# A change to a kernel

A Trainium2 kernel in Tile for eight cores. Each change is traced through the code before it is run; then its result is given, and at the end why.

## The inputs

From the reference program:

~~~python
kernel_name = 'mk_seq_postln_d1_jaxref_r4_859797'
~~~

The reference program's inputs, by name, type and shape, before any split over the cores:

~~~text
L0_attn_x: bfloat16 [2, 1024, 512]
L0_attn_Wq: bfloat16 [512, 512]
L0_attn_bq: bfloat16 [512]
L0_attn_Wk: bfloat16 [128, 512]
L0_attn_bk: bfloat16 [128]
L0_attn_Wv: bfloat16 [128, 512]
L0_attn_bv: bfloat16 [128]
L0_attn_Wo: bfloat16 [512, 512]
L0_attn_bo: bfloat16 [512]
L0_ffn_gate_w: bfloat16 [1408, 512]
L0_ffn_up_w: bfloat16 [1408, 512]
L0_ffn_down_w: bfloat16 [512, 1408]
L0_ffn_gate_s: bfloat16 [1408]
L0_ffn_up_s: bfloat16 [1408]
L0_ffn_down_s: bfloat16 [512]
~~~

## The kernel

This version passes the check below. Parts that the changes do not touch are left out, as marked.

~~~python
from collections import deque
import numpy as np
import concourse.bass as bass
import concourse.tile as tile
from concourse import mybir
from concourse.libnrt import PhysicalAddress, get_dma_mask_from_physical, logical_to_physical_core_id
F32 = mybir.dt.float32
BF = mybir.dt.bfloat16
FH = mybir.dt.float16
U32 = mybir.dt.uint32
I32 = mybir.dt.int32
AF = mybir.ActivationFunctionType
OP = mybir.AluOpType
AX = mybir.AxisListType
P = 128
D = 512
INTER = 1408
NI = INTER // P
SEQ = 1024
QW = 0.4
def input_shard_spec():
    return {"L0_attn_x": ("core_a", None, None)}
def _tables():
    inv = 1.0 / 10000.0 ** (np.arange(0, 16, 2, dtype=np.float32) / np.float32(16))
    ang = np.arange(SEQ, dtype=np.float32)[:, None] * inv[None, :].astype(np.float32)
    c = np.concatenate([np.cos(ang), np.cos(ang)], -1)
    s = np.concatenate([-np.sin(ang), np.sin(ang)], -1)
    cs = np.stack([c, s], 1).astype(np.float32)
    return np.ascontiguousarray(cs.reshape(8, P, 32).transpose(1, 0, 2))
def kernel(tc, ins, outs):
# ... lines 31 to 36 left out
    with ExitStack() as es, nc.allow_low_precision(reason="bf16 and fp16 operands"), nc.allow_non_contiguous_dma(reason="broadcast rows"):
        con = es.enter_context(tc.sbuf_pool(name="con", bufs=1))
        wk = es.enter_context(tc.sbuf_pool(name="wk", bufs=2))
        pp = es.enter_context(tc.sbuf_pool(name="pp", bufs=8))
        ps_s = es.enter_context(tc.psum_pool(name="ps_s", bufs=1))
        ps_o = es.enter_context(tc.psum_pool(name="ps_o", bufs=2))
        ps_m = es.enter_context(tc.psum_pool(name="ps_m", bufs=2))
        wkT = con.tile([P, 4, 128], BF, name="wkT")
        wkn = con.tile([P, D], BF, name="wkn")
        wvn = con.tile([P, D], BF, name="wvn")
        wvT = con.tile([P, 4, 128], BF, name="wvT")
        wqT = [con.tile([P, 4, 256], BF, name=f"wqT{h}") for h in range(2)]
        woT = con.tile([P, 4, D], BF, name="woT")
        gT = con.tile([P, 4, INTER], BF, name="gT")
        uT = con.tile([P, 4, INTER], BF, name="uT")
        dT = con.tile([P, NI, D], BF, name="dT")
        xT0 = [con.tile([P, 4, 256], BF, name=f"xT0{j}") for j in range(2)]
        xT1 = con.tile([P, 4, 512], BF, name="xT1")
        xoT = [con.tile([P, 4, P], BF, name=f"xoT{t}") for t in range(2)]
        xown = [con.tile([P, D], BF, name=f"xown{t}") for t in range(2)]
        xob = [con.tile([P, D], BF, name=f"xob{t}") for t in range(2)]
        csq = con.tile([P, 2, 2, 16], F32, name="csq")
        cs = con.tile([P, 8, 2, 16], F32, name="cs")
        idh = con.tile([P, P], FH, name="idh")
        idb = con.tile([P, P], BF, name="idb")
        brow = con.tile([P, 768], BF, name="brow")
        bo_b = con.tile([P, D], BF, name="bo_b")
        zero = con.tile([P, P], BF, name="zero")
        ones = con.tile([P, P], BF, name="ones")
        warm = con.tile([P, 512], BF, name="warm")
        gs_b = con.tile([P, INTER], BF, name="gs_b")
        us_b = con.tile([P, INTER], BF, name="us_b")
        qB = con.tile([P, 256], F32, name="qB")
        ds_b = con.tile([P, D], BF, name="ds_b")
        dsh = con.tile([P, D], BF, name="dsh")
        Kn = [con.tile([P, 4, 2, 4, 32], FH, name=f"Kn{u}") for u in range(2)]
        Vn = [con.tile([P, 4, 8, 32], BF, name=f"Vn{u}") for u in range(2)]
        Qn = [con.tile([P, 2, 4, 4, 32], FH, name=f"Qn{t}") for t in range(2)]
        Qt = [con.tile([P, 2, 4, 32], FH, name=f"Qt{t}") for t in range(2)]
        KT = [con.tile([P, 2, 256], FH, name=f"KT{u}") for u in range(4)]
        QT = [[con.tile([P, 4, P], FH, name=f"QT{t}{g}") for g in range(2)] for t in range(2)]
        SUM = con.tile([P, 2, 2, 16], F32, name="SUM")
        onat = [con.tile([P, D], BF, name=f"onat{t}") for t in range(2)]
        n2 = [con.tile([P, 32], F32, name=f"n2_{t}") for t in range(2)]
        top = [con.tile([P, 1], F32, name=f"top_{t}") for t in range(2)]
        oh = [con.tile([P, 32], F32, name=f"oh_{t}") for t in range(2)]
        noh = [con.tile([P, 32], F32, name=f"noh_{t}") for t in range(2)]
        otop = [con.tile([P, D], BF, name=f"otop{t}") for t in range(2)]
        gath = [con.tile([P, 7, D], BF, name=f"gath{t}") for t in range(2)]
        x1c = [con.tile([P, D], BF, name=f"x1c{t}") for t in range(2)]
        z20 = con.tile([P, D], F32, name="z20")
        oT1 = con.tile([P, 4, P], BF, name="oT1")
        eps = con.tile([P, 1], F32, name="eps")
        mhalf = con.tile([P, 1], F32, name="mhalf")
        okb = con.tile([P, 2, 32], BF, name="okb")
        flag = con.tile([1, 1], I32, name="flag")
        res = [con.tile([P, D], BF, name=f"res{t}") for t in range(2)]
# ... lines 94 to 130 left out
        junk = wk.tile([P, 1], BF, name="junk")
        nc.scalar.activation(junk[:], warm[:, 0:1], AF.Exp)
        now = [-900.0]
        dve_end = [900.0]
        class Dve:
            def __getattr__(self, name):
                op = getattr(nc.vector, name)
                def call(*a, **k):
                    src = a[1] if len(a) > 1 and hasattr(a[1], "dtype") else a[0]
                    n = 1
                    for d in src.shape[1:]:
                        n *= d
                    fast = name == "tensor_copy" and src.dtype not in (F32, U32, I32)
                    dve_end[0] = max(dve_end[0], now[0] + 400) + n * (0.52 if fast else 1.05) + (200 if n <= 64 else 110)
                    return op(*a, **k)
                return call
        dve = Dve()
        def after_dve(more=0):
            return dve_end[0] + 250 + more
        cols = [0]
        def mm(out, lhsT, rhs, start, stop, **kw):
            n = 1
            for d in rhs.shape[1:]:
                n *= d
            cols[0] += n
            nc.tensor.matmul(out, lhsT=lhsT, rhs=rhs, start=start, stop=stop, **kw)
        def tr(out, in_, ident):
            cols[0] += P
            nc.tensor.transpose(out, in_, ident)
        def kv_mm(u, ps, h, tiles=(0, 1, 2, 3)):
            w = wkT if h == 0 else wvT
            for n, i in enumerate(tiles):
                xs = xT1[:, :, i * P : (i + 1) * P] if u else xT0[i // 2][:, :, (i % 2) * P : (i % 2 + 1) * P]
                for kt in range(4):
                    mm(ps[:, n, :], xs[:, kt, :], w[:, kt, :], kt == 0, False)
                mm(ps[:, n, :], ones[:], brow[:, 512 + h * 128 : 640 + h * 128], False, True)
        def v_copy(u, ps, eng):
            eng(Vn[u][:, :, :, 0:16], ps[:].rearrange("p t (h d) -> p t h d", d=16))
        def k_rope(u, ps, i0=0, n=4, between=None):
            kin = ps.rearrange("p t (h d) -> p t h d", d=16)
            ct = cs[:, 4 * u + i0 : 4 * u + i0 + n]
            t1 = wk.tile([P, 4, 8, 16], FH, name="t1")[:, 0:n]
            t2 = wk.tile([P, 4, 8, 16], FH, name="t2")[:, 0:n]
            dve.tensor_tensor(t2[:, :, :, 0:8], kin[:, :, :, 8:16], ct[:, :, 1, 0:8].unsqueeze(2).to_broadcast([P, n, 8, 8]), OP.mult)
            dve.tensor_tensor(t2[:, :, :, 8:16], kin[:, :, :, 0:8], ct[:, :, 1, 8:16].unsqueeze(2).to_broadcast([P, n, 8, 8]), OP.mult)
            dve.tensor_tensor(t1, kin, ct[:, :, 0].unsqueeze(2).to_broadcast([P, n, 8, 16]), OP.mult)
            if between:
                between()
            kout = Kn[u][:, i0 : i0 + n].rearrange("p t g j d -> p t (g j) d")[:, :, :, 0:16]
            dve.tensor_tensor(kout, t1, t2, OP.add)
        def k_tr(u, i0, pt):
            for i in range(2):
                for gg in range(2):
                    tr(pt[:, gg, i, :], Kn[u][:, i0 + i, gg].rearrange("p j d -> p (j d)"), idh[:])
        def k_copy(u, pt, eng):
            eng(KT[u][:].rearrange("p g (t k) -> p g t k", k=P), pt)
        def x_tr(t, pt):
            for kt in range(4):
                tr(pt[:, kt, :], xown[t][:, kt * P : (kt + 1) * P], idb[:])
            dve.tensor_copy(xoT[t][:], pt)
        def q_mm(t, gg, ps):
            for kt in range(4):
                mm(ps, xoT[t][:, kt, :], wqT[gg][:, kt, :], (kt == 0), False)
            mm(ps, ones[:], brow[:, gg * 256 : (gg + 1) * 256], False, True)
        def q_rope(t, gg, src):
            qin = src.rearrange("p (h d) -> p h d", d=16)
            t1 = wk.tile([P, 16, 16], FH, name="tq1")
            t2 = wk.tile([P, 16, 16], FH, name="tq2")
            dve.tensor_tensor(t2[:, :, 0:8], qin[:, :, 8:16], csq[:, t, 1, 0:8].unsqueeze(1).to_broadcast([P, 16, 8]), OP.mult)
            dve.tensor_tensor(t2[:, :, 8:16], qin[:, :, 0:8], csq[:, t, 1, 8:16].unsqueeze(1).to_broadcast([P, 16, 8]), OP.mult)
            dve.tensor_tensor(t1[:], qin, csq[:, t, 0].unsqueeze(1).to_broadcast([P, 16, 16]), OP.mult)
            a = t1[:].rearrange("p (j r) d -> p j r d", r=4)
            b = t2[:].rearrange("p (j r) d -> p j r d", r=4)
            o = Qn[t][:, gg].rearrange("p r j d -> p j r d")[:, :, :, 0:16]
            dve.tensor_tensor(o, a, b, OP.add)
        def qheads(t):
            return Qn[t][:].rearrange("p g r j d -> p (g r j) d")
        def q_norm(t, sq):
            dve.tensor_reduce(n2[t][:], sq[:], AX.X, OP.add)
            dve.tensor_reduce(top[t][:], n2[t][:], AX.X, OP.max)
        def q_shift(t):
            dve.tensor_reduce(top[t][:], n2[t][:], AX.X, OP.max)
            ohm = wk.tile([P, 32], F32, name="ohm")
            dve.tensor_scalar(ohm[:], n2[t][:], top[t][:], -30000.0, OP.is_ge, OP.mult)
            dve.scalar_tensor_tensor(qheads(t)[:, :, 16:17], n2[t][:].unsqueeze(2), -QW, ohm[:].unsqueeze(2), OP.mult, OP.add)
        def q_tr(t, gg, pt):
            for r in range(4):
                tr(pt[:, r, :], Qn[t][:, gg, r].rearrange("p j d -> p (j d)"), idh[:])
        def q_copy(t, gg, pt, eng):
            eng(QT[t][gg][:], pt)
        steps = [(0, 0, c) for c in range(4)] + [(0, 1, c) for c in range(8)] + [(0, 0, c) for c in range(4, 8)]
        steps += [(1, gg, c) for gg in range(2) for c in range(8)]
        def unit(m):
            return steps[m][0] * 2 + steps[m][1]
        def scores(m, h):
            t, gg, c = steps[m]
            s = ps_s.tile([P, 2, 512], F32, tag="sa" if h == 0 else "sb", name="pss")
            for i in range(2):
                j = 2 * h + i
                nc.tensor.matmul(
                    s[:, i, :],
                    lhsT=KT[c // 2][32 * j : 32 * j + 32, gg, (c % 2) * P : (c % 2 + 1) * P],
                    rhs=QT[t][gg][32 * j : 32 * j + 32].rearrange("p r q -> p (r q)"),
                    start=True, stop=True,
                )
            now[0] += 904
            e = pp.tile([P, 2, 512], BF, tag="e", name="e")
            nc.scalar.activation(e[:], s[:], AF.Exp, scale=0.25)
            return e
        qtt = con.tile([P, 2, 2, P], FH, name="qtt")
        mxt = con.tile([P, 2, 2], F32, name="mxt")
        qdone, locked = [0], [False]
        otile = {}
        obs = {}
        ready = [False, False]
        def get_o(m):
            if unit(m) not in otile:
                otile[unit(m)] = ps_o.tile([P, 512], F32, tag="o", name="pso")
            return otile[unit(m)]
        def pv(m, ea, eb):
            t, gg, c = steps[m]
            o = get_o(m)
            for j in range(4):
                e = ea if j < 2 else eb
                nc.tensor.matmul(
                    o[32 * j : 32 * j + 32, :],
                    lhsT=Vn[c // 4][:, c % 4, gg * 4 + j, :],
                    rhs=e[:, j % 2, :],
                    start=(c == 0), stop=(c == 7), tile_position=(0, 32 * j), skip_group_check=True,
                )
        def gen_kvq():
            pt = ps_m.tile([P, 4, P], BF, tag="m", name="psx1")
            x_tr(1, pt[:])
            yield 0
            pk1 = ps_m.tile([P, 4, 128], F32, tag="m", name="psk1")
# ... lines 266 to 268 left out
            k_rope(1, pk1[:])
            kdone = after_dve()
            yield 0
            ps = ps_m.tile([P, D], F32, tag="m", name="psq")
            q_mm(1, 0, ps[:, 0:256])
            yield 0
            q_mm(1, 1, ps[:, 256:512])
            q_rope(1, 0, ps[:, 0:256])
            yield min(kdone, 10500)
            pt = ps_m.tile([P, 2, 2, 2, P], FH, tag="m", name="pskt1")
            for i in range(2):
                k_tr(1, 2 * i, pt[:, i])
            for i in range(2):
                k_copy(2 + i, pt[:, i], dve.tensor_copy)
            kdone = after_dve()
            q_rope(1, 1, ps[:, 256:512])
            top_head(0)
            yield min(kdone, 14000)
            pv1 = ps_m.tile([P, 4, 128], F32, tag="m", name="psv1")
            kv_mm(1, pv1[:, 0:2], 1, (0, 1))
            yield 0
            kv_mm(1, pv1[:, 2:4], 1, (2, 3))
            v_copy(1, pv1, dve.tensor_copy)
            yield 0
        def gen_k0b():
            kv_mm(0, pv0[:, 2:4], 1, (2, 3))
            v_copy(0, pv0, dve.tensor_copy)
            yield 0
            ptb = ps_m.tile([P, 2, 2, P], FH, tag="m", name="pskt0b")
            k_tr(0, 2, ptb)
            k_copy(1, ptb[:], dve.tensor_copy)
            q_rope(0, 1, qB[:])
            qdone[0] = after_dve()
            yield 0
        def gen_q0b():
            yield min(qdone[0], 5000)
            pt = ps_m.tile([P, 4, P], FH, tag="m", name="psqt")
            q_tr(0, 1, pt)
            q_copy(0, 1, pt[:], dve.tensor_copy)
            yield 0
        def top_head(t):
            dve.tensor_scalar(oh[t][:], n2[t][:], top[t][:], None, OP.is_ge)
            q = qheads(t)[:, :, 0:16]
            qm = wk.tile([P, 2, 4, 4, 16], FH, name="qm")
            dve.tensor_tensor(qm[:].rearrange("p g r j d -> p (g r j) d"), q, oh[t][:].unsqueeze(2).to_broadcast([P, 32, 16]), OP.mult)
            for gg in range(2):
                dve.tensor_reduce(Qt[t][:, gg, :, 0:16], qm[:, gg].rearrange("p r j d -> p j d r"), AX.X, OP.add)
        def top_scores(t, h):
            ps = ps_m.tile([P, 512], F32, tag="m", name=f"pstops{h}")
            for i in range(2):
                for gg in range(2):
                    mm(ps[:, i * 256 : (i + 1) * 256], qtt[:, t, gg, :], KT[2 * h + i][:, gg, :], (gg == 0), (gg == 1))
            dve.tensor_reduce(mxt[:, t, h : h + 1], ps[:], AX.X, OP.max)
            return ps
        def gen_tops():
            q = qheads(1)[:, :, 0:16]
            sq = wk.tile([P, 32, 16], BF, name="sq1")
            dve.tensor_tensor(sq[:], q, q, OP.mult)
            q_norm(1, sq)
            top_head(1)
            yield after_dve()
            pt = ps_m.tile([P, 2, 2, P], FH, tag="m", name="pstop")
            for t in (1, 0):
                for gg in range(2):
                    tr(pt[:, t, gg, :], Qt[t][:, gg].rearrange("p j d -> p (j d)"), idh[:])
            dve.tensor_copy(qtt[:], pt[:])
            yield after_dve()
            for h in range(2):
                top_scores(1, h)
                yield 0
            mt = wk.tile([P, 1], F32, name="mt")
            dve.tensor_tensor(mt[:], mxt[:, 1, 0:1], mxt[:, 1, 1:2], OP.max)
            free = after_dve()
            a = wk.tile([P, 32], F32, name="sa")
            dve.tensor_scalar(a[:], n2[1][:], QW, None, OP.mult)
            b = wk.tile([P, 32], F32, name="sb")
            dve.scalar_tensor_tensor(b[:], a[:], mt[:], oh[1][:], OP.subtract, OP.mult)
            dve.tensor_tensor(qheads(1)[:, :, 16:17], b[:].unsqueeze(2), a[:].unsqueeze(2), OP.subtract)
            done = after_dve()
            yield free
            locked[0] = True
            tops = [top_scores(0, 0)]
            yield done
            pt = ps_o.tile([P, 2, 4, P], FH, tag="o", name="psqt")
            for gg in range(2):
                q_tr(1, gg, pt[:, gg])
            for gg in range(2):
                q_copy(1, gg, pt[:, gg], dve.tensor_copy)
            yield 0
            tops.append(top_scores(0, 1))
            yield 0
            ready[1] = True
            t = 0
            dve.tensor_scalar(noh[t][:], n2[t][:], top[t][:], None, OP.is_lt)
            nm = wk.tile([P, 1], F32, name="nm")
            dve.tensor_scalar(nm[:], mxt[:, t, 0:1], mxt[:, t, 1:2], -0.25, OP.max, OP.mult)
            yield 0
            et = wk.tile([P, 2, 512], BF, name="et")
            for h in range(2):
                nc.scalar.activation(et[:, h, :], tops[h][:], AF.Exp, bias=nm[:], scale=0.25)
            locked[0] = False
            extra[0] = 1800
            yield max(after_dve(), now[0]) + 2000
            pt = ps_m.tile([P, 8, P], BF, tag="m", name="pset")
            for c in range(8):
                tr(pt[:, c, :], et[:, c // 4, (c % 4) * P : (c % 4 + 1) * P], idb[:])
            eT = wk.tile([P, 8, P], BF, name="eT")
            dve.tensor_copy(eT[:], pt[:])
            yield after_dve()
            po = ps_m.tile([P, 8, 17], F32, tag="m", name="psot")
            for c in range(8):
                mm(po[:], eT[:, c, :], Vn[c // 4][:, c % 4, :, 0:17], (c == 0), (c == 7))
                if c == 3:
                    yield 0
            rt = wk.tile([P, 8], F32, name="rt")
            dve.reciprocal(rt[:], po[:, :, 16])
            ot = wk.tile([P, 8, 16], BF, name="ot")
            dve.tensor_tensor(ot[:], po[:, :, 0:16], rt[:].unsqueeze(2).to_broadcast([P, 8, 16]), OP.mult)
            for gg in range(2):
                a = ot[:, gg * 4 : gg * 4 + 4].unsqueeze(2).to_broadcast([P, 4, 4, 16])
                w = oh[t][:, gg * 16 : gg * 16 + 16].rearrange("p (r j) -> p j r", r=4).unsqueeze(3).to_broadcast([P, 4, 4, 16])
                dve.tensor_tensor(otop[t][:, gg * 256 : (gg + 1) * 256].rearrange("p (j r d) -> p j r d", r=4, d=16), a, w, OP.mult)
            ready[0] = True
            yield 0
        def gen_fin(t, gg, apart):
            ob = obs[t * 2 + gg]
            yield after_dve()
            while apart and not ready[0]:
                yield None
            pt = ps_m.tile([P, 4, 4, 32], BF, tag="m", name="psob")
            for r in range(4):
                tr(pt[:, r].rearrange("p j d -> p (j d)"), ob[:, r * P : (r + 1) * P], idb[:])
            dve.tensor_copy(SUM[:, t, gg, :].rearrange("p (r j) -> p r j", r=4), pt[:, :, :, 16])
            rec = wk.tile([P, 16], F32, name="rec")
            dve.tensor_scalar(rec[:], SUM[:, t, gg, :], 1e-35, None, OP.max)
            dve.reciprocal(rec[:], rec[:])
            if apart:
                dve.tensor_tensor(rec[:], rec[:], noh[t][:, gg * 16 : gg * 16 + 16], OP.mult)
            ov_ = onat[t][:, gg * 256 : (gg + 1) * 256]
            dve.tensor_tensor(
                ov_.rearrange("p (j r d) -> p r j d", r=4, d=16), pt[:, :, :, 0:16],
                rec[:].rearrange("p (r j) -> p r j", r=4).unsqueeze(3).to_broadcast([P, 4, 4, 16]), OP.mult)
            if apart:
                dve.tensor_tensor(ov_, ov_, otop[t][:, gg * 256 : (gg + 1) * 256], OP.add)
            yield after_dve()
        def rsqrt_dve(var):
            v = wk.tile([P, 1], F32, name="rs_v")
            dve.tensor_scalar(v[:], var, 1e-5, None, OP.add)
            b = wk.tile([P, 1], U32, name="rs_b")
            dve.tensor_scalar(b[:], v[:].bitcast(U32), 1, None, OP.logical_shift_right)
            y = wk.tile([P, 1], F32, name="rs_y")
            dve.tensor_scalar(y[:].bitcast(I32), b[:].bitcast(I32), -1.0, float(0x5F3759DF), OP.mult, OP.add)
            for _ in range(2):
                a = wk.tile([P, 1], F32, name="rs_a")
                dve.tensor_scalar(a[:], y[:], y[:], v[:], OP.mult, OP.mult)
                dve.tensor_scalar(a[:], a[:], -0.5, 1.5, OP.mult, OP.add)
                y2 = wk.tile([P, 1], F32, name="rs_y")
                dve.tensor_scalar(y2[:], y[:], a[:], None, OP.mult)
                y = y2
            return y
        def ln_stats(zs, how="pool"):
            st = wk.tile([P, len(zs), 6], F32, name=f"st{len(zs)}")
            for i, z in enumerate(zs):
                dve.bn_stats(st[:, i, :], z)
            mv = wk.tile([P, 2], F32, name="mv")
            dve.bn_aggr(mv[:], st[:])
            if how == "dve":
                return mv, rsqrt_dve(mv[:, 1:2])
            if how == "act":
                nm = wk.tile([P, 1], F32, name="nm1")
                dve.tensor_scalar(nm[:], mv[:, 0:1], -1.0, None, OP.mult)
                lv = wk.tile([P, 1], F32, name="rs_l")
                nc.scalar.activation(lv[:], mv[:, 1:2], AF.Ln, bias=eps[:])
                y = wk.tile([P, 1], F32, name="rs_y")
                nc.scalar.activation(y[:], lv[:], AF.Exp, scale=-0.5)
                return mv, y, nm
            y = wk.tile([P, 1], F32, name="rs_y")
            v = wk.tile([P, 1], F32, name="rs_v")
            nc.gpsimd.tensor_scalar(v[:], mv[:, 1:2], 1e-5, None, OP.add)
            nc.gpsimd.tensor_tensor(y[:], v[:], mhalf[:], OP.pow)
            return mv, y
        def ln_apply(dst, z, mv, y):
            dve.tensor_scalar(dst, z, mv[:, 0:1], y[:], OP.subtract, OP.mult)
        def lnorm(dst, z, how="pool"):
            ln_apply(dst, z, *ln_stats([z], how))
        def trans4(dst, src):
            pt = ps_m.tile([P, 4, P], BF, tag="m", name="pst4")
            for kt in range(4):
                tr(pt[:, kt, :], src[:, kt * P : (kt + 1) * P], idb[:])
            dve.tensor_copy(dst, pt[:])
        def gen_ln1(t):
            oT = wk.tile([P, 4, P], BF, name="oT")
            trans4(oT[:], onat[t])
            yield after_dve()
            ps = ps_m.tile([P, D], F32, tag="m", name="psy")
            for kt in range(4):
                mm(ps[:], oT[:, kt, :], woT[:, kt, :], (kt == 0), (kt == 3))
                if kt == 1:
                    yield 0
            z = wk.tile([P, D], F32, name="z")
            dve.tensor_tensor(z[:], ps[:], xob[t][:], OP.add)
            lnorm(x1c[t][:], z[:], "dve")
            yield after_dve()
        def silu_gate(pg, n):
            th = wk.tile([P, 4, P], F32, name="th")
            nc.scalar.activation(th[:, 0:n], pg[:, 0:n], AF.Tanh, scale=0.5)
            sg = wk.tile([P, 4, P], F32, name="sg", bufs=3)
            dve.scalar_tensor_tensor(sg[:, 0:n], th[:, 0:n], 1.0, pg[:, 0:n], OP.add, OP.mult)
            return sg
        def gen_ffn(t, z2):
            x1T = wk.tile([P, 4, P], BF, name="x1T")
            trans4(x1T[:], x1c[t])
            yield after_dve()
            hT = wk.tile([P, NI, P], BF, name="hT")
            for i0 in range(0, NI, 4):
                n = min(4, NI - i0)
                pg = ps_m.tile([P, 4, P], F32, tag="m", name="psg")
                pu = ps_m.tile([P, 4, P], F32, tag="m", name="psu")
                for (pw, w) in ((pg, gT), (pu, uT)):
                    for i in range(n):
                        for kt in range(4):
                            mm(pw[:, i, :], w[:, kt, (i0 + i) * P : (i0 + i + 1) * P], x1T[:, kt, :], (kt == 0), (kt == 3))
                            if kt % 2 == 1:
                                yield 0
                        if pw is pu and i == 0:
                            sg = silu_gate(pg, n)
                        if pw is pu and i == n - 1:
                            dve.tensor_tensor(hT[:, i0 : i0 + n, :], sg[:, 0:n], pu[:, 0:n], OP.mult)
            yield after_dve()
            pf = ps_m.tile([P, D], F32, tag="m", name="psf")
            mm(pf[:], idb[:], x1c[t][:], True, False)
            for i in range(NI):
                mm(pf[:], hT[:, i, :], dT[:, i, :], False, (i == NI - 1))
                yield 0
            nc.scalar.copy(z2, pf[:])
            yield 0
        def safe_rows(t):
            sm = SUM[:, t].rearrange("p g h -> p (g h)")
            ge = wk.tile([P, 32], F32, name="okge")
            nc.gpsimd.tensor_scalar(ge[:], sm, 1e-30, None, OP.is_ge)
            if t == 0:
                nc.gpsimd.tensor_tensor(ge[:], ge[:], noh[0][:], OP.mult)
            le = wk.tile([P, 32], F32, name="okle")
            nc.gpsimd.tensor_scalar(le[:], sm, 1e34, None, OP.is_le)
            nc.gpsimd.tensor_tensor(okb[:, t, :], ge[:], le[:], OP.mult)
        def gen_safe0():
            safe_rows(0)
            yield 0
        def gen_ot1():
            pt = ps_m.tile([P, 2, P], BF, tag="m", name="psot1")
            for kt in range(2):
                tr(pt[:, kt, :], onat[1][:, kt * P : (kt + 1) * P], idb[:])
            dve.tensor_copy(oT1[:, 0:2, :], pt[:])
            yield 0
        def folds():
            for t in range(2):
                nc.gpsimd.tensor_tensor(xob[t][:], xown[t][:], bo_b[:], OP.add)
            for kt in range(4):
                nc.gpsimd.tensor_tensor(gT[:, kt, :], gT[:, kt, :], gs_b[:], OP.mult)
            for kt in range(4):
                nc.gpsimd.tensor_tensor(uT[:, kt, :], uT[:, kt, :], us_b[:], OP.mult)
            nc.gpsimd.tensor_scalar(dsh[:], ds_b[:], 0.5, None, OP.mult)
            for i in range(NI):
                nc.gpsimd.tensor_tensor(dT[:, i, :], dT[:, i, :], dsh[:], OP.mult)
            for t in range(2):
                nc.gpsimd.memset(gath[t][:], 0.0)
        nc.vector.tensor_copy(idb[:], idh[:])
        wt = ps_s.tile([P, 2, 512], F32, tag="sa", name="pswarm")
        def dummy(n):
            for _ in range(n):
                nc.tensor.matmul(wt[:, 1, :], lhsT=zero[:], rhs=warm[:], start=True, stop=True)
        def w_tr(dst, w):
            pt = ps_o.tile([P, 4, P], BF, tag="o", name="pswt")
            for kt in range(4):
                tr(pt[:, kt, :], w[:, kt * P : (kt + 1) * P], idb[:])
            nc.scalar.copy(dst[:], pt[:])
        dummy(6)
        ptx = ps_m.tile([P, 4, P], BF, tag="m", name="psx0")
        x_tr(0, ptx[:])
        dummy(2)
        psqa = ps_o.tile([P, 512], F32, tag="o", name="psqa")
        psqb = ps_s.tile([P, 2, 512], F32, tag="sb", name="psqb")
# ... lines 551 to 554 left out
        sq0 = wk.tile([P, 2, 4, 4, 16], F32, name="sq0")
        nc.scalar.copy(qB[:], psqb[:, 0, 0:256])
        for gg, src in ((1, qB[:]), (0, psqa[:, 0:256])):
            nc.scalar.activation(sq0[:, gg].rearrange("p r j d -> p j r d"), src.rearrange("p (j r d) -> p j r d", r=4, d=16), AF.Square)
        nc.scalar.dma_start(xown[1][:], xr[bass.ds(blk * 2 + 1, 1), :, :].rearrange("a p d -> p (a d)"))
        def n2_half(gg):
            nc.vector.tensor_reduce(n2[0][:, gg * 16 : gg * 16 + 16], sq0[:, gg].rearrange("p r j d -> p (r j) d"), AX.X, OP.add)
        n2_half(1)
        nc.gpsimd.memset(Kn[1][:], 0.0)
        nc.gpsimd.memset(Kn[1][:, :, :, :, 16:17], 1.0)
        nc.gpsimd.memset(Kn[1][:, :, :, :, 17:18], 64.0)
        nc.gpsimd.memset(Vn[1][:], 1.0)
        nc.gpsimd.memset(Qt[0][:], 0.0)
        nc.gpsimd.memset(Qn[1][:], 0.0)
        nc.gpsimd.memset(Qt[1][:], 0.0)
        dummy(2)
        pka = ps_m.tile([P, 2, 128], F32, tag="m", name="psk0a")
        kv_mm(0, pka, 0, (0, 1))
        k_rope(0, pka[:], 0, 2, lambda: n2_half(0))
        pkb = ps_m.tile([P, 2, 128], F32, tag="m", name="psk0b")
# ... lines 575 to 577 left out
        pta = ps_s.tile([P, 2, 2, P], FH, tag="sb", name="pskt0a")
# ... lines 579 to 581 left out
        ptq = ps_o.tile([P, 4, P], FH, tag="o", name="psqt0")
        q_tr(0, 0, ptq)
        q_copy(0, 0, ptq[:], nc.vector.tensor_copy)
        pv0 = ps_m.tile([P, 4, 128], F32, tag="m", name="psv0")
        kv_mm(0, pv0[:, 0:2], 1, (0, 1))
        k_rope(0, pkb[:], 2, 2)
        folds()
        lanes = []
        def slot(m):
            for l in list(lanes):
                if l[1] > now[0] or (locked[0] and l is not main):
                    continue
                n = next(l[0], "end")
                print('DBG', m, round(now[0]), lanes.index(l), n, round(dve_end[0]))
                if n == "end":
                    lanes.remove(l)
                    continue
                if n is not None:
                    l[1] = n
                    return True
            return False
        lag, extra = [0.0], [0]
        def window(m, h):
            c0, w0 = cols[0], lag[0]
            def work():
                return w0 + (cols[0] - c0) / 1.95
            while work() < 330 and slot(m):
                pass
            short = (880 if m < 2 else 560) + extra[0] - (cols[0] - c0)
            extra[0] = 0
            while short > 64 and w0 < 400:
                o = get_o(m)
                first = not started.get(unit(m))
                n = min(512, max(short, 128))
                nc.tensor.matmul(o[:, 0:n], lhsT=zero[:], rhs=warm[:, 0:n], start=first, stop=first, skip_group_check=True)
                short -= n
            lag[0] = max(0.0, work() - 584)
        def chain(*gs):
            for g in gs:
                yield from g
        started = {}
        now[0], dve_end[0] = -900.0, 900.0
        main = [chain(gen_k0b(), gen_q0b(), gen_kvq(), gen_tops()), 0]
        lanes.append(main)
        es_ = {}
        es_[0] = (scores(0, 0), scores(0, 1))
        for m in range(32):
# ... lines 629 to 634 left out
            if m % 2 == 1:
                for mm_ in (m - 1, m):
                    pv(mm_, *es_.pop(mm_))
                started[unit(m)] = True
                lag[0] += 535
            if steps[m][2] == 7 and m < 31:
                ob = wk.tile([P, 512], BF, name="ob", bufs=3)
                dve.tensor_copy(ob[:], otile[unit(m)][:])
                obs[unit(m)] = ob
                if unit(m) == 1:
                    lanes.append([gen_fin(0, 1, True), 0])
                elif unit(m) == 0:
                    lanes.append([chain(gen_fin(0, 0, True), gen_safe0(), gen_ln1(0), gen_ffn(0, z20[:])), 0])
                else:
                    lanes.insert(0, [chain(gen_fin(1, 0, False), gen_ot1()), 0])
        def fill(n):
            c0 = cols[0]
            while lanes and cols[0] - c0 < n:
                for l in lanes:
                    l[1] = 0
                slot(32)
        obt = wk.tile([P, 512], BF, name="obt")
        nc.scalar.copy(obt[:], otile[3][:])
        z1 = [ps_s.tile([P, 2, 512], F32, tag=tg, name="psz") for tg in ("sa", "sb")]
        for h in range(2):
            zh = z1[h][:, 0, 0:256]
            mm(zh, idb[:], xob[1][:, h * 256 : (h + 1) * 256], True, False)
            for kt in range(2):
                mm(zh, oT1[:, kt, :], woT[:, kt, h * 256 : (h + 1) * 256], False, False)
        pt = ps_o.tile([P, 4, 4, 32], BF, tag="o", name="psob")
        for r in range(4):
            tr(pt[:, r].rearrange("p j d -> p (j d)"), obt[:, r * P : (r + 1) * P], idb[:])
        rec = wk.tile([P, 4, 4], F32, name="recf")
        nc.vector.reciprocal(rec[:], pt[:, :, :, 16])
        nc.vector.tensor_tensor(
            onat[1][:, 256:512].rearrange("p (j r d) -> p r j d", r=4, d=16), pt[:, :, :, 0:16],
            rec[:].unsqueeze(3).to_broadcast([P, 4, 4, 16]), OP.mult)
        nc.vector.tensor_copy(SUM[:, 1, 1, :].rearrange("p (r j) -> p r j", r=4), pt[:, :, :, 16])
        safe_rows(1)
        fill(1800)
        pt = ps_o.tile([P, 2, P], BF, tag="o", name="psot1")
        for kt in range(2):
            tr(pt[:, kt, :], onat[1][:, (kt + 2) * P : (kt + 3) * P], idb[:])
        nc.scalar.copy(oT1[:, 2:4, :], pt[:])
        nc.scalar.preload_act_table_set("natural_log_exp_and_others")
        fill(600)
        for h in range(2):
            for kt in (2, 3):
                mm(z1[h][:, 0, 0:256], oT1[:, kt, :], woT[:, kt, h * 256 : (h + 1) * 256], False, kt == 3)
        def ln_halves(dst, zs, mv, y, nm):
            nmy = wk.tile([P, 1], F32, name="nmy")
            nc.scalar.activation(nmy[:], nm[:], AF.Identity, scale=y[:])
            nc.scalar.activation(dst[:, 256:512], zs[1], AF.Identity, bias=nmy[:], scale=y[:])
            ln_apply(dst[:, 0:256], zs[0], mv, y)
        zs = [z1[h][:, 0, 0:256] for h in range(2)]
        stats = ln_stats(zs, "act")
        pc = ps_o.tile([1, 64], F32, tag="o", name="pscnt")
        nc.tensor.matmul(pc[:], lhsT=warm[:, 0:1], rhs=okb[:].rearrange("p t h -> p (t h)"), start=True, stop=True)
        nc.vector.tensor_reduce(flag[:], pc[:], AX.X, OP.add)
        ln_halves(x1c[1], zs, *stats)
        nc.scalar.preload_act_table_set("silu_and_others")
        fill(3000)
        x1T = wk.tile([P, 4, P], BF, name="x1T")
        trans4(x1T[:], x1c[1])
        fill(1 << 30)
        hT = wk.tile([P, NI, P], BF, name="hT")
        chunks = [(0, 4), (4, 4), (8, 3)]
        pgs = [po_.tile([P, 4, P], F32, tag=tg, name="psg") for po_, tg in ((ps_m, "m"), (ps_m, "m"), (ps_o, "o"))]
        pus = [ps_s.tile([P, 2, 512], F32, tag="sa", name="psu"), ps_s.tile([P, 2, 512], F32, tag="sb", name="psu"), ps_o.tile([P, 512], F32, tag="o", name="psu")]
        pus = [pus[0][:, 0, :], pus[1][:, 0, :], pus[2][:]]
        pus = [a.rearrange("p (i q) -> p i q", q=P) for a in pus]
        def proj(pw, w, i0, n):
            for i in range(n):
                for kt in range(4):
                    mm(pw[:, i, :], w[:, kt, (i0 + i) * P : (i0 + i + 1) * P], x1T[:, kt, :], (kt == 0), (kt == 3))
        sgs = []
        for (i0, n), pg in zip(chunks, pgs):
            proj(pg, gT, i0, n)
            sg = wk.tile([P, 4, P], F32, name="sg", bufs=3)
            nc.scalar.activation(sg[:, 0:n], pg[:, 0:n], AF.Silu)
            sgs.append(sg)
            if i0 == 0:
                lnorm(res[0][:], z20[:])
        nc.scalar.preload_act_table_set("natural_log_exp_and_others")
        for (i0, n), pu, sg in zip(chunks, pus, sgs):
            proj(pu, uT, i0, n)
            nc.vector.scalar_tensor_tensor(hT[:, i0 : i0 + n, :], sg[:, 0:n], 2.0, pu[:, 0:n], OP.mult, OP.mult)
        pf = [ps_m.tile([P, 256], F32, tag="m", name="psf") for h in range(2)]
        for h in range(2):
            mm(pf[h][:], idb[:], x1c[1][:, h * 256 : (h + 1) * 256], True, False)
            for i in range(8):
                mm(pf[h][:], hT[:, i, :], dT[:, i, h * 256 : (h + 1) * 256], False, False)
# ... lines 727 to 732 left out
        with tc.If(good < P * 63):
            for t in range(2):
                nc.vector.memset(qheads(t)[:, :, 16:18], 0.0)
                mxs = wk.tile([P, 32, 2], F32, name="mxs")
                for rnd in range(2):
                    for gg in range(2):
                        pt = ps_m.tile([P, 4, P], FH, tag="m", name="psqf")
# ... lines 740 to 743 left out
                    for gg in range(2):
                        for r in range(4):
                            for j in range(4):
                                for h in range(2):
                                    ps = ps_m.tile([P, 512], F32, tag="m", name="psmx")
# ... lines 749 to 757 left out
                    mneg = wk.tile([P, 32], F32, name="mneg")
# ... lines 759 to 762 left out
                for gg in range(2):
# ... lines 764 to 767 left out
                    ob = wk.tile([P, 512], BF, name="ob", bufs=3)
# ... lines 769 to 775 left out
                rs = wk.tile([P, D], BF, name="rs")
# ... lines 777 to 800 left out
~~~

## The check

Each version is built for the chip and then run in the instruction-level simulator with its race detector on. The run must end, and the outputs must be finite and agree with the reference within bounds. A version can fail by a data race, a semaphore race, a deadlock, NaN or inf, wrong values, a read of memory that it has not written, or a refusal by the build. The simulator fills memory that was never written with NaN and refuses most reads of bytes that still belong to an earlier tile. Tile gives a tile its slot at its first write; tiles of one tag take their slots in the order in which the code first writes them, while other ready work may be reordered; a deadlock over slots is found when the kernel is built. The race detector takes semaphore waits and drains, with what follows from them, as order. Queue order serves between TensorE's matmuls and transposes, except in the row-tile case below; on another engine it does not order a compute instruction's write after an earlier compute instruction's read, whatever the distance. It also counts as data races, when nothing orders them, two engines on one PSUM bank and 32-partition quadrant, reads included; two matmuls from different row tiles of one tiling mode into one bank and quadrant; and two Pool instructions in which different Q7 cores both read or both write the same 16 partitions, the cores being counted from each operand's start partition. A wait on an engine's compute instruction covers its earlier compute instructions. Most reads of SBUF or PSUM bytes last written under another tensor's name are refused, padding included.

## Change 1, to the kernel above

~~~diff
--- before.py
+++ after.py
@@ -282,10 +282,12 @@
                 k_copy(2 + i, pt[:, i], dve.tensor_copy)
             kdone = after_dve()
             q_rope(1, 1, ps[:, 256:512])
-            top_head(0)
             yield min(kdone, 14000)
             pv1 = ps_m.tile([P, 4, 128], F32, tag="m", name="psv1")
             kv_mm(1, pv1[:, 0:2], 1, (0, 1))
+            yield 0
+            top_tr(0)
+            qdone[0] = after_dve()
             yield 0
             kv_mm(1, pv1[:, 2:4], 1, (2, 3))
             v_copy(1, pv1, dve.tensor_copy)
@@ -305,6 +307,7 @@
             pt = ps_m.tile([P, 4, P], FH, tag="m", name="psqt")
             q_tr(0, 1, pt)
             q_copy(0, 1, pt[:], dve.tensor_copy)
+            top_head(0)
             yield 0
         def top_head(t):
             dve.tensor_scalar(oh[t][:], n2[t][:], top[t][:], None, OP.is_ge)
@@ -320,74 +323,77 @@
                     mm(ps[:, i * 256 : (i + 1) * 256], qtt[:, t, gg, :], KT[2 * h + i][:, gg, :], (gg == 0), (gg == 1))
             dve.tensor_reduce(mxt[:, t, h : h + 1], ps[:], AX.X, OP.max)
             return ps
+        def top_tr(t):
+            pt = ps_m.tile([P, 2, P], FH, tag="m", name="pstop")
+            for gg in range(2):
+                tr(pt[:, gg, :], Qt[t][:, gg].rearrange("p j d -> p (j d)"), idh[:])
+            dve.tensor_copy(qtt[:, t], pt[:])
         def gen_tops():
             q = qheads(1)[:, :, 0:16]
             sq = wk.tile([P, 32, 16], BF, name="sq1")
             dve.tensor_tensor(sq[:], q, q, OP.mult)
             q_norm(1, sq)
+            yield qdone[0]
+            locked[0] = True
+            tops = [top_scores(0, 0)]
+            yield 0
+            tops.append(top_scores(0, 1))
+            dve.tensor_scalar(noh[0][:], n2[0][:], top[0][:], None, OP.is_lt)
+            nm = wk.tile([P, 1], F32, name="nm")
+            dve.tensor_scalar(nm[:], mxt[:, 0, 0:1], mxt[:, 0, 1:2], -0.25, OP.max, OP.mult)
+            done = after_dve()
             top_head(1)
-            yield after_dve()
-            pt = ps_m.tile([P, 2, 2, P], FH, tag="m", name="pstop")
-            for t in (1, 0):
-                for gg in range(2):
-                    tr(pt[:, t, gg, :], Qt[t][:, gg].rearrange("p j d -> p (j d)"), idh[:])
-            dve.tensor_copy(qtt[:], pt[:])
-            yield after_dve()
+            headed = after_dve()
+            yield done
+            et = wk.tile([P, 2, 512], BF, name="et")
             for h in range(2):
-                top_scores(1, h)
-                yield 0
+                nc.scalar.activation(et[:, h, :], tops[h][:], AF.Exp, bias=nm[:], scale=0.25)
+            locked[0] = False
+            extra[0] = 1800
+            done = now[0] + 3000
+            yield headed
+            top_tr(1)
+            tdone = after_dve()
+            yield done
+            pt = ps_m.tile([P, 8, P], BF, tag="m", name="pset")
+            for c in range(8):
+                tr(pt[:, c, :], et[:, c // 4, (c % 4) * P : (c % 4 + 1) * P], idb[:])
+            eT = wk.tile([P, 8, P], BF, name="eT")
+            dve.tensor_copy(eT[:], pt[:])
+            edone = after_dve()
+            yield tdone
+            top_scores(1, 0)
+            yield edone
+            top_scores(1, 1)
             mt = wk.tile([P, 1], F32, name="mt")
             dve.tensor_tensor(mt[:], mxt[:, 1, 0:1], mxt[:, 1, 1:2], OP.max)
-            free = after_dve()
             a = wk.tile([P, 32], F32, name="sa")
             dve.tensor_scalar(a[:], n2[1][:], QW, None, OP.mult)
             b = wk.tile([P, 32], F32, name="sb")
             dve.scalar_tensor_tensor(b[:], a[:], mt[:], oh[1][:], OP.subtract, OP.mult)
             dve.tensor_tensor(qheads(1)[:, :, 16:17], b[:].unsqueeze(2), a[:].unsqueeze(2), OP.subtract)
-            done = after_dve()
-            yield free
-            locked[0] = True
-            tops = [top_scores(0, 0)]
+            done = min(after_dve(), 26000)
+            yield 0
+            po = ps_m.tile([P, 8, 17], F32, tag="m", name="psot")
+            for c in range(8):
+                mm(po[:], eT[:, c, :], Vn[c // 4][:, c % 4, :, 0:17], (c == 0), (c == 7))
+                if c == 3:
+                    yield 0
             yield done
             pt = ps_o.tile([P, 2, 4, P], FH, tag="o", name="psqt")
             for gg in range(2):
                 q_tr(1, gg, pt[:, gg])
             for gg in range(2):
                 q_copy(1, gg, pt[:, gg], dve.tensor_copy)
-            yield 0
-            tops.append(top_scores(0, 1))
-            yield 0
             ready[1] = True
-            t = 0
-            dve.tensor_scalar(noh[t][:], n2[t][:], top[t][:], None, OP.is_lt)
-            nm = wk.tile([P, 1], F32, name="nm")
-            dve.tensor_scalar(nm[:], mxt[:, t, 0:1], mxt[:, t, 1:2], -0.25, OP.max, OP.mult)
-            yield 0
-            et = wk.tile([P, 2, 512], BF, name="et")
-            for h in range(2):
-                nc.scalar.activation(et[:, h, :], tops[h][:], AF.Exp, bias=nm[:], scale=0.25)
-            locked[0] = False
-            extra[0] = 1800
-            yield max(after_dve(), now[0]) + 2000
-            pt = ps_m.tile([P, 8, P], BF, tag="m", name="pset")
-            for c in range(8):
-                tr(pt[:, c, :], et[:, c // 4, (c % 4) * P : (c % 4 + 1) * P], idb[:])
-            eT = wk.tile([P, 8, P], BF, name="eT")
-            dve.tensor_copy(eT[:], pt[:])
-            yield after_dve()
-            po = ps_m.tile([P, 8, 17], F32, tag="m", name="psot")
-            for c in range(8):
-                mm(po[:], eT[:, c, :], Vn[c // 4][:, c % 4, :, 0:17], (c == 0), (c == 7))
-                if c == 3:
-                    yield 0
             rt = wk.tile([P, 8], F32, name="rt")
             dve.reciprocal(rt[:], po[:, :, 16])
             ot = wk.tile([P, 8, 16], BF, name="ot")
             dve.tensor_tensor(ot[:], po[:, :, 0:16], rt[:].unsqueeze(2).to_broadcast([P, 8, 16]), OP.mult)
             for gg in range(2):
                 a = ot[:, gg * 4 : gg * 4 + 4].unsqueeze(2).to_broadcast([P, 4, 4, 16])
-                w = oh[t][:, gg * 16 : gg * 16 + 16].rearrange("p (r j) -> p j r", r=4).unsqueeze(3).to_broadcast([P, 4, 4, 16])
-                dve.tensor_tensor(otop[t][:, gg * 256 : (gg + 1) * 256].rearrange("p (j r d) -> p j r d", r=4, d=16), a, w, OP.mult)
+                w = oh[0][:, gg * 16 : gg * 16 + 16].rearrange("p (r j) -> p j r", r=4).unsqueeze(3).to_broadcast([P, 4, 4, 16])
+                dve.tensor_tensor(otop[0][:, gg * 256 : (gg + 1) * 256].rearrange("p (j r d) -> p j r d", r=4, d=16), a, w, OP.mult)
             ready[0] = True
             yield 0
         def gen_fin(t, gg, apart):
@@ -411,6 +417,27 @@
             if apart:
                 dve.tensor_tensor(ov_, ov_, otop[t][:, gg * 256 : (gg + 1) * 256], OP.add)
             yield after_dve()
+        def gen_fin0():
+            while not ready[0]:
+                yield None
+            yield after_dve()
+            pt = ps_m.tile([P, 2, 4, 4, 32], BF, tag="m", name="psob")
+            for gg in range(2):
+                for r in range(4):
+                    tr(pt[:, gg, r].rearrange("p j d -> p (j d)"), obs[gg][:, r * P : (r + 1) * P], idb[:])
+            sums = pt[:].rearrange("p g r j d -> p (g r j) d")[:, :, 16]
+            den = wk.tile([P, 32], F32, name="den")
+            dve.tensor_scalar(den[:], sums, 1e-35, None, OP.max)
+            rec = wk.tile([P, 32], F32, name="rec0")
+            dve.tensor_tensor(rec[:], noh[0][:], den[:], OP.divide)
+            for gg in range(2):
+                dve.tensor_tensor(
+                    onat[0][:, gg * 256 : (gg + 1) * 256].rearrange("p (j r d) -> p r j d", r=4, d=16), pt[:, gg, :, :, 0:16],
+                    rec[:, gg * 16 : gg * 16 + 16].rearrange("p (r j) -> p r j", r=4).unsqueeze(3).to_broadcast([P, 4, 4, 16]), OP.mult)
+            dve.tensor_tensor(onat[0][:], onat[0][:], otop[0][:], OP.add)
+            done = after_dve()
+            dve.tensor_copy(SUM[:, 0].rearrange("p g h -> p (g h)"), sums)
+            yield done
         def rsqrt_dve(var):
             v = wk.tile([P, 1], F32, name="rs_v")
             dve.tensor_scalar(v[:], var, 1e-5, None, OP.add)
@@ -604,18 +631,19 @@
         def window(m, h):
             c0, w0 = cols[0], lag[0]
             def work():
-                return w0 + (cols[0] - c0) / 1.95
-            while work() < 330 and slot(m):
+                return w0 + (cols[0] - c0) / 1.9
+            while work() < (560 if m >= 8 else 420) and slot(m):
                 pass
             short = (880 if m < 2 else 560) + extra[0] - (cols[0] - c0)
+            short = min(short, int((570 - work()) * 1.9) + extra[0])
             extra[0] = 0
-            while short > 64 and w0 < 400:
+            while short > 64:
                 o = get_o(m)
                 first = not started.get(unit(m))
                 n = min(512, max(short, 128))
                 nc.tensor.matmul(o[:, 0:n], lhsT=zero[:], rhs=warm[:, 0:n], start=first, stop=first, skip_group_check=True)
                 short -= n
-            lag[0] = max(0.0, work() - 584)
+            lag[0] = max(0.0, work() - 570)
         def chain(*gs):
             for g in gs:
                 yield from g
@@ -636,16 +664,14 @@
                 for mm_ in (m - 1, m):
                     pv(mm_, *es_.pop(mm_))
                 started[unit(m)] = True
-                lag[0] += 535
+                lag[0] += 550
             if steps[m][2] == 7 and m < 31:
                 ob = wk.tile([P, 512], BF, name="ob", bufs=3)
                 dve.tensor_copy(ob[:], otile[unit(m)][:])
                 obs[unit(m)] = ob
-                if unit(m) == 1:
-                    lanes.append([gen_fin(0, 1, True), 0])
-                elif unit(m) == 0:
-                    lanes.append([chain(gen_fin(0, 0, True), gen_safe0(), gen_ln1(0), gen_ffn(0, z20[:])), 0])
-                else:
+                if unit(m) == 0:
+                    lanes.append([chain(gen_fin0(), gen_safe0(), gen_ln1(0), gen_ffn(0, z20[:])), 0])
+                elif unit(m) == 2:
                     lanes.insert(0, [chain(gen_fin(1, 0, False), gen_ot1()), 0])
         def fill(n):
             c0 = cols[0]
~~~

### Trace

1. The diff, hunk by hunk.
- `gen_kvq`: `top_head(0)` leaves. `top_tr(0)` enters between the two V halves, with one more yield, and `qdone[0]` is reassigned.
- `gen_q0b`: `top_head(0)` arrives (`oh[0]`, `qm`, `Qt[0]`).
- `top_tr`: a `[P, 2, P]` FH tile on tag "m", copied to `qtt[:, t]`.
- `gen_tops`: tile 0's top scores and exps now come before tile 1's. `pstop`, `pset` and `psot` on "m" and `psqt` on "o" are reordered.
- `gen_fin0`: replaces two `gen_fin(0, …, True)` with a `[P, 2, 4, 4, 32]` BF tile on "m", plus `den` and `rec0`.
- `window`: new thresholds and dummy counts on `otile`.
- Main loop: lag is 550, and lanes are added only for units 0 and 2.

2. Are `top_head(0)`'s inputs written at the new place? It reads `qheads(0)[:, :, 0:16]`, `n2[0]` and `top[0]`. `Qn[0][:, 1]` comes from `q_rope(0, 1, qB[:])` in `gen_k0b`, which the chain runs before `gen_q0b`. `Qn[0][:, 0]` must already exist because `q_tr(0, 0, ptq)` precedes the loop. `n2[0]` is written by `n2_half(1)` and by `n2_half(0)` inside the first `k_rope`. The printed writer of `top[0]` is `q_shift`; its call lies in left-out lines before the loop, which the diff does not touch. `Qt[0]` is zeroed by `nc.gpsimd.memset(Qt[0][:], 0.0)` before the reduces fill columns 0:16. All the writers precede, and Tile adds the cross-engine waits.

3. Do the "m" slots hold around `top_tr(0)`? The tag has two slots. First writes run `psq`, `pskt1`, `psv1`, `pstop`. `psv1` takes `pskt1`'s slot after its `k_copy`, and `pstop` takes `psq`'s after `q_rope(1, 1, …)`. Meanwhile `psv1` keeps its slot with half of its columns done. `kv_mm(1, pv1[:, 2:4], …)` then writes a bank it already owns, so nothing waits in a circle. The start flag of tile 2 clears the bank's bits, but tiles 0 and 1 are closed by then, and the Trainium skill's PSUM page says bits are cleared, not data.

4. Is V of the second half still in time? Its first use is step 8 (unit 1, c = 4), traced by `pv` at m = 9. `now` in a window is about 908 + 904·(2m+h). The cap `min(kdone, 14000)` opens by m = 7, h = 1 (14468). The first 1280 columns go before that, at m = 6, h = 1, where `now` (12660) is past `kdone` (near 12600). At m = 7, h = 1, `top_tr` brings work to 135, below 420, so the second half follows in the same window. That leaves two iterations before the read.

5. Tile 0's top scores: `qtt[:, 0]` is copied in `top_tr(0)`, and `top_scores(0, h)` reads `KT[0..3]`, all copied earlier by `k_copy`. `qtt[:, 1]` is untouched until `top_tr(1)`. `tops` holds both "m" slots until the two exps. `locked[0] = True` keeps other lanes out, and `top_head(1)` uses no PSUM. `nm` needs both `mxt` columns, and each reduce precedes it. After the exps both slots free, and `top_tr(1)` takes one. No tile that the exps need is requested behind them.

6. Rest of `gen_tops`: `pset` is copied to `eT` in its own chunk. `top_scores(1, 0)` and `top_scores(1, 1)` are each reduced at once. `po` is then held over `yield done` until `dve.reciprocal(rt[:], po[:, :, 16])` and the product into `ot` that follows it. Between them only `psqt` is written, on tag "o". The unit 0 lane can run meanwhile, but `while not ready[0]: yield None` stops it before any tile. `ready[0]` is set after `otop[0]`. `oh[0]` is not overwritten by `top_head(1)`, which writes `oh[1]`.

7. Can `psqt` on "o" be stranded behind `otile[0]` and `otile[1]`? Unit 1 ends at m = 11, where `dve.tensor_copy(ob[:], otile[unit(m)][:])` frees its slot. A rough run gives `qdone` near 15400, top scores at m = 8 to 9, exps at m = 10 to 11, `done = now[0] + 3000` near 24000, and `pset` at m = 12 or 13. `psqt` therefore comes after m = 11 and takes the slot of `otile[1]`; `otile[0]` keeps the other until m = 15. `otile[2]` is requested only from m = 16. This closes without a cycle.

8. Is `QT[1]` written before `scores(16, …)`? By that hand count the second top score falls at m = 13 or 14 and the `psot` chunks at m = 14, so `psqt` lands close to the edge at m = 15. `ready[1] = True` directly follows the copies, yet no printed line reads `ready[1]`. Some loop lines are left out, and what they do when the copies are late is not decidable here. The cap `min(after_dve(), 26000)` lets the transposes go from m = 14, h = 0. A residual risk stays open.

9. `gen_fin0`: the tile is 2·4·4·32·2 = 2048 bytes, exactly one bank. `obs[1]` (m = 11) and `obs[0]` (m = 15) both exist when `ready[0]` lets it pass, since the lane is added only at unit 0. The "ob" tag has three buffers; `obs[2]` at m = 23 takes the third, so holding two blocks nothing. `sums` flattens (g r j), the same index as `noh[0]` and `SUM[:, 0, gg, (r j)]`. Each DVE instruction has at most one PSUM input: `sums` alone, or `pt` with `rec` from SBUF. Narrow PSUM reads at element alignment are allowed by that same PSUM page.

10. Arithmetic: `rec = noh / max(sum, 1e-35)` replaces a reciprocal followed by a multiply by `noh`. For the top head `noh` is 0, so the quotient is 0 and `otop` supplies the value. For the other heads `otop` is 0 through `oh`. Is `OP.divide` legal in `tensor_tensor`? The VectorE page of the Trainium skill names hardware divide ALU steps for reciprocal; it does not list this form, so a small doubt remains. `SUM[:, 0]` is copied before the chain enters `gen_safe0`, which is its reader.

11. `window` without `w0 < 400`: `short` stays an integer through `int(...)`, and n lies in 128..512. A dummy multiplies `zero` by `warm`. Before `started` it uses `start=True`, and the later `pv` at c = 0 starts again; afterwards it adds zeros. `get_o(m)` always names a unit whose last `pv` is still ahead, so no dummy touches an evicted tile.

12. Interleaving late: `gen_fin(1, 0, False)` is inserted ahead of the FFN lane. If `psob` asks for a slot while `psg` and `psu` hold both, those two already own banks, and their remaining matmuls do not need `psob`, so they can finish. `z20` is produced before `fill(1 << 30)` returns.

13. Weighing: no fault is certain. The riskiest access is the read of `QT[1]` by `scores(16)`, whose copies end just before `ready[1] = True`; no guarding reader is printed. Next is `OP.divide`. Slots, indices and first writes all closed, `psqt`'s slot by the unit 1 copy at m = 11. The forecast is a pass.

Verdict before the run: it passes the check (chance of passing: 72 in 100).

### Result

The version deadlocked.

~~~text
concourse.bass_interp.DeadlockException: Deadlock detected!
Tile psob_1065 (needed by I-1066, InstMatmult from kernel.py::159) is waiting for a slot of tag 'm' of pool 'ps_m' (bufs=2); all of that tag's slots are held by psg_1020, psu_1021.
If the tiles on a line above must be live at the same time, raise bufs= for their tag or give some of them another tag.
Core 0, ins I-1067, InstMatmult from kernel.py::159 deadlocked waiting for instruction I-1066, InstMatmult from kernel.py::159 to start in instruction I-1067
Core 0, ins I-1068, InstMatmult from kernel.py::159 deadlocked waiting for instruction I-1066, InstMatmult from kernel.py::159 to start in instruction I-1068
Core 0, ins I-1070, InstTensorCopy from kernel.py::145 deadlocked waiting for instruction I-1067, InstMatmult from kernel.py::159 to complete in instruction I-1070
Core 0, ins I-1070, InstTensorCopy from kernel.py::145 deadlocked waiting for instruction I-1069, InstMatmult from kernel.py::159 to complete in instruction I-1070
Core 0, ins I-1070, InstTensorCopy from kernel.py::145 deadlocked waiting for instruction I-1068, InstMatmult 
~~~

## Trying a fix

The message says that the first write of `psob` waits for tag 'm', whose two slots `psg_1020` and `psu_1021` hold. This `psob` belongs to `gen_fin(1, 0, False)`: the one in `gen_fin0` precedes the FFN in its own lane, and the last one uses `ps_o`. `gen_ffn` yields inside its `psg`/`psu` loops, and `lanes.insert(0, ...)` lets the unit 2 lane cut in. Its transposes stand ahead of the remaining `psu` matmuls on TensorE, so they cannot finish first, contrary to step 12. The new lanes and `window` thresholds moved the FFN to such a point. One repair is to keep the inserted lane off 'm' there. `gen_ot1` has the same slip. Tag 'o' fits both: the copy that makes `obs[2]` also frees the slot of `otile[2]`. The message is cut after I-1070.

~~~diff
--- before.py
+++ after.py
@@ -402,5 +402,5 @@
             while apart and not ready[0]:
                 yield None
-            pt = ps_m.tile([P, 4, 4, 32], BF, tag="m", name="psob")
+            pt = ps_o.tile([P, 4, 4, 32], BF, tag="o", name="psob")
             for r in range(4):
                 tr(pt[:, r].rearrange("p j d -> p (j d)"), ob[:, r * P : (r + 1) * P], idb[:])
@@ -543,5 +543,5 @@
             yield 0
         def gen_ot1():
-            pt = ps_m.tile([P, 2, P], BF, tag="m", name="psot1")
+            pt = ps_o.tile([P, 2, P], BF, tag="o", name="psot1")
             for kt in range(2):
                 tr(pt[:, kt, :], onat[1][:, kt * P : (kt + 1) * P], idb[:])
~~~

From m = 24 only `otile[3]` stays on tag 'o', so `psob` and then `psot1` use the other slot. Each is written and read within one chunk, and both fit a bank. The PSUM total is unchanged. What remains is `trans4(x1T[:], x1c[1])` after `fill(3000)`: it needs the FFN past its last `psg`/`psu` pair, which a column count allows. Faults that the deadlock hid, in values or in `OP.divide`, are the larger risk. Chance of passing: 80 in 100.

The patched version stopped with an error in the simulator.

~~~text
concourse.bass_interp.WorkerFailure: Worker process crashed during simulation: 1 (exit code 1), 2 (exit code 1), 3 (exit code 1), 4 (exit code 1), 5 (exit code 1), 6 (exit code 1), 7 (exit code 1), 8 (exit code 1)
Worker 1 raised NotImplementedError: DVE TensorTensor wait:S[DVE_88]>=84 out=[dt.float32@rec0_870_set:[[32, 128], [1, 32]]] in=[dt.float32@noh_0_170_set:[[32, 128], [1, 32]], dt.float32@den_868_set:[[32, 128], [1, 32]]] op=AluOpType.divide  update:S[DVE_88]++1 layer=timed_kernel: divide has no VectorE implementation on trn2 (neuron-cc rejects it); use GpSimd
(The other workers' errors are in this exception's `raised`, and on stderr.)
~~~

### A second try, on top of the first

The slot deadlock is gone: the build ended, and a second fault that it hid now shows. The workers' simulation stops at the DVE TensorTensor with output `rec0_870`, inputs `noh_0_170` and `den_868`, and op `divide`; the message says that divide has no VectorE implementation on trn2. That is `dve.tensor_tensor(rec[:], noh[0][:], den[:], OP.divide)` in `gen_fin0`, a line of the change and the doubt that step 10 left open. It is the only printed `OP.divide`. The repair is to supply noh/den from operations that VectorE has: `dve.reciprocal` of `den`, then a product with `noh[0]`, the form that `gen_fin` already uses. GpSimd, which the message offers, is not used here; VectorE keeps the quotient beside its producer and consumers.

~~~diff
--- before.py
+++ after.py
@@ -430,5 +430,6 @@
             dve.tensor_scalar(den[:], sums, 1e-35, None, OP.max)
             rec = wk.tile([P, 32], F32, name="rec0")
-            dve.tensor_tensor(rec[:], noh[0][:], den[:], OP.divide)
+            dve.reciprocal(rec[:], den[:])
+            dve.tensor_tensor(rec[:], rec[:], noh[0][:], OP.mult)
             for gg in range(2):
                 dve.tensor_tensor(
~~~

`den` is at least 1e-35, so its reciprocal is at most 1e35 and finite in fp32; `noh[0]` is 0 or 1, so the product equals the intended quotient up to rounding. No tile is added. The extra instruction moves the `dve_end` estimate by a few hundred units, so lane chunks may shift, but the tag 'o' tiles no longer depend on where the FFN stands. Unseen value or race faults remain the main risk. Chance of passing: 84 in 100.

The patched version passed the check.

The run confirms that the two tag moves and the `reciprocal` with `mult` pass together; it was not made on a chip. The patch cures both faults and keeps the change, giving up only the single divide. Moving `psot1` was never tested alone, nor which retiming set the deadlock off. `trans4(x1T[:], x1c[1])` after `fill(3000)` still takes "m". It need not find the FFN past its last pair, as the first try says, but it must not fall where `psg` and `psu` both hold slots and the `sg` read of `psg` is not yet emitted.

## Why change 1 failed

Two rules decide the case. The first is about slots: the first writes of one tag follow code order, by the check's text, and a slot is free only after its tile's last access. The check's text lets other ready work be reordered, but the first message shows `psg_1020` and `psu_1021` still holding both slots, so what the code emits behind the waiting transpose on TensorE likely did not pass it.

The tries explain the `psu` slot. The `psg` slot needs its own reason, since its `sg` read needs no later matmul. The code emits that read only after the `i == 0` matmuls of `pu`. At a yield among these it therefore stands on VectorE behind the inserted lane's own reads of `psob`, so that wait is a cycle too. The printed part of the message does not reach this read; its place is inferred from the code and from `psg_1020` still holding a slot. Once `silu_gate` has been emitted, the `psg` slot can free ahead of the lane, so the insertion deadlocks only at those early yields.

The kernel before the change had the same insertion on "m"; only its timing protected it.

The second rule comes from the simulator's message: VectorE has no divide on trn2, in `tensor_tensor` as elsewhere, so a quotient there is a `reciprocal` and a product. Before the change `gen_fin` used that form.

On a chip. The build stops while the instructions are being ordered, so no program exists and nothing reaches a chip.

The trace in hindsight. Step 12 went wrong. It met the very case, "If `psob` asks for a slot while `psg` and `psu` hold both", and closed it with "their remaining matmuls do not need `psob`, so they can finish". Independence of data is not enough: the lane at index 0 is served first, and its transposes enter the one TensorE queue before those matmuls.

Step 13's "Slots, indices and first writes all closed" falls with it. Step 9 counted the bank and the "ob" buffers for `gen_fin0` only, not the "m" slot of the lane that stays with `gen_fin`.

Step 10 raised the right doubt about `OP.divide` and left it small; it was a second fault, hidden because the build stopped first. Naming divide steps for reciprocal does not give `tensor_tensor` a divide. Step 8's risk over `ready[1]` did not show: the patched version passes with those lines as the change left them.

To carry over. When a change retimes interleaved generators that share a PSUM tag, list the tiles open at each yield; a lane inserted there that takes a slot of that tag on the same in-order engine deadlocks if every release waits on an instruction that the code emits later on a queue which that lane blocks. An operation that is new on an engine needs its own proof that the engine has it.
